# A change to a kernel

A Trainium2 kernel in raw Bass. Each change is traced through the code before it is run; then its result is given, and at the end why.

## The inputs

From the reference program:

~~~python
kernel_name = 'mk_seq_postln_d2_jaxref_r8_f0d519'
~~~

The reference program's inputs, by name, type and shape:

~~~text
L0_attn_x: float32 [4, 1024, 128]
L0_attn_in_proj_w: float32 [772, 128]
L0_attn_conv_w: float32 [512, 4]
L0_attn_conv_b: float32 [512]
L0_attn_dt_bias: float32 [4]
L0_attn_A_log: float32 [4]
L0_attn_D: float32 [4]
L0_attn_norm_w: float32 [256]
L0_attn_out_proj_w: float32 [128, 256]
L0_attn_gate_w: float32 [512, 128]
L0_attn_up_w: float32 [512, 128]
L0_attn_down_w: float32 [128, 512]
L0_attn_mixer_scale: float32 [128]
L0_attn_mlp_scale: float32 [128]
L0_ffn_W: float32 [8, 128, 128]
L0_ffn_b: float32 [8, 128]
L0_ffn_Wg: float32 [8, 128]
L0_ffn_bg: float32 [8]
L1_attn_ln_g: float32 [128]
L1_attn_ln_b: float32 [128]
L1_attn_w_qkv: float32 [128, 384]
L1_attn_b_qkv: float32 [384]
L1_attn_w_rel: float32 [8, 16]
L1_attn_w_out: float32 [128, 128]
L1_attn_b_out: float32 [128]
L1_ffn_w_gate: float32 [128, 8]
L1_ffn_c_fc: float32 [8, 128, 384]
L1_ffn_c_proj: float32 [8, 192, 128]
~~~

## The kernel

This version passes the check below. Parts that the changes do not touch are left out, as marked.

~~~python
from contextlib import ExitStack
import numpy as np
import concourse.bass as bass
from concourse import mybir
F32 = mybir.dt.float32
BF16 = mybir.dt.bfloat16
I32 = mybir.dt.int32
U32 = mybir.dt.uint32
ALU = mybir.AluOpType
ACT = mybir.ActivationFunctionType
AX = mybir.AxisListType
P = 128
# ... lines 13 to 15 left out
NT = L // P
HALF = L // 2
HT = NT // 2
D_INNER = 256
NSTATE = 128
SSM_HEADS = 4
SSM_DIM = D_INNER // SSM_HEADS
TAPS = 4
CONV_TILES = (D_INNER + 2 * NSTATE) // P
# ... lines 25 to 29 left out
HD = D // HEADS
QUAD = 4
# ... lines 32 to 37 left out
OWN_ROWS = len(PARTS) * HD
# ... lines 39 to 41 left out
VSTEP = HD + 1
# ... lines 43 to 57 left out
PROJECTED = [(0, n) for n in range(6)] + [(1, n) for n in range(6)]
CONVOLVED = [i for i, (H, n) in enumerate(PROJECTED) if n < CONV_TILES]
N_PROJ = len(PROJECTED)
N_CONV = len(CONVOLVED)
# ... lines 62 to 74 left out
TURN_NO = {kind_b: i for i, kind_b in enumerate(TURNS)}
# ... lines 76 to 85 left out
def build(nc, t):
    with ExitStack() as ctx:
        def sb(name, shape, dt=F32):
            return ctx.enter_context(nc.sbuf_tensor(name, shape, dt))
# ... lines 90 to 99 left out
        ident = sb("ident", [P, P])
        ident16 = sb("ident16", [P, P], BF16)
        ones = sb("ones", [P, P])
        ones16 = sb("ones16", [P, P], BF16)
        upto = sb("upto", [P, P])
        after = sb("after", [P, P])
# ... lines 106 to 109 left out
        w_in = sb("w_in", [P, 2 * D_INNER + 2 * NSTATE + SSM_HEADS])
        conv_w = sb("conv_w", [P, CONV_TILES, TAPS])
        conv_b = sb("conv_b", [P, CONV_TILES])
        dt_bias = sb("dt_bias", [P, SSM_HEADS])
        a_neg = sb("a_neg", [P, SSM_HEADS])
# ... lines 115 to 130 left out
        w_qkv = sb("w_qkv", [P, 3 * D])
        b_q = sb("b_q", [P, 1])
        b_k = sb("b_k", [P, 1])
        b_v = sb("b_v", [P, D])
        w_proj = sb("w_proj", [P, D])
        b_proj = sb("b_proj", [P, D])
        rel_own = sb("rel_own", [P, 1])
        rel_other = sb("rel_other", [P, 1])
        M_COLS, T_COLS = 16396, 14136
        space = sb("space", [P, M_COLS + T_COLS])
        M, T = space[:, 0:M_COLS], space[:, M_COLS:M_COLS + T_COLS]
        raw = M[:, 0:4108].rearrange("p (f n) -> p f n", f=CONV_TILES)
# ... lines 143 to 152 stand in the diff
        AQ = M[0:SCORE_ROWS + SHIFT_PARTS, 0:8192].bitcast(BF16).rearrange("p (h n) -> p h n", h=HEADS)
        BK = M[0:SCORE_ROWS + SHIFT_PARTS, 8192:16384].bitcast(BF16).rearrange("p (h n) -> p h n", h=HEADS)
        hidT = T[:, 0:4096].rearrange("p (f n) -> p f n", f=HID_TILES)
        junk = T[:, 0:1024].rearrange("p (t d) -> p t d", t=NT)
        x1n = T[:, 2048:3072].rearrange("p (t d) -> p t d", t=NT)
        silu_g = T[:, 4096:5120].rearrange("p (s n) -> p s n", s=2)
        g3T = T[0:3 * E, 5120:5632].bitcast(BF16)
        gT = T[0:E, 5632:6656]
        xs = T[:, 6656:8704].rearrange("p (s n) -> p s n", s=XS_SLOTS)
        qrest = T[:, 1024:2048]
        qf = T[:, 6656:7680]
        kf = T[:, 7680:8704]
# ... lines 165 to 194 left out
        rstd_mix = sb("rstd_mix", [P, NT])
        ss = sb("ss", [P, NT])
        rstd3 = sb("rstd3", [P, NT])
        o_rec = sb("o_rec", [P, HT, QUAD])
        smax = sb("smax", [P, 2, 16])
        shift16 = sb("shift16", [P, SHIFT_PARTS, 16], BF16)
        shiftT = sb("shiftT", [SHIFT_PARTS * 16, P], BF16)
        dtz = sb("dtz", [P, NT, SSM_HEADS])
        dtu = sb("dtu", [P, NT, SSM_HEADS])
        dts = sb("dts", [P, NT, SSM_HEADS])
        dts2 = sb("dts2", [P, NT, SSM_HEADS])
# ... lines 206 to 212 stand in the diff
        hst = sb("hst", [P, 2, SSM_HEADS, SSM_DIM])
        hdec = sb("hdec", [P, SSM_HEADS, SSM_DIM])
        lg = sb("lg", [P, NT, E])
        sc = sb("sc", [P, NT, E])
        red = sb("red", [P, NT])
        top8 = sb("top8", [P, NT, 8])
        idx8 = sb("idx8", [P, NT, 8], U32)
        idxf = sb("idxf", [P, NT, 8])
        pick = sb("pick", [P, TOPK, NT, E])
        pw = sb("pw", [P, TOPK, NT, E])
        gsel = sb("gsel", [P, NT, E])
# ... lines 224 to 239 left out
        def carve(cols):
            place[0] += cols
            assert place[0] <= M_COLS
            return M[:, place[0] - cols:place[0]]
# ... lines 244 to 251 left out
        res = carve(B * NT * TOPK * D).rearrange("p (b t d) -> p b t d", b=B, t=NT)
        fin = carve(B * NT * D).rearrange("p (b t d) -> p b t d", b=B, t=NT)
        fin_mv = carve(4 * NT).rearrange("p (s t k) -> p s t k", s=2, t=NT)
        fin_var = carve(2 * NT).rearrange("p (s t) -> p s t", s=2)
        fin_rstd = carve(2 * NT).rearrange("p (s t) -> p s t", s=2)
        fin_shift = carve(2 * NT).rearrange("p (s t) -> p s t", s=2)
        ex_ids = sb("ex_ids", [P, 2, CAP_TILES], U32)
        ps = ctx.enter_context(nc.psum_tensor("ps", [P, 8, HALF], F32))
        def sem(name):
            return ctx.enter_context(nc.semaphore(name))
        S = type("Stages", (), {n: sem(n) for n in """
# ... lines 263 to 270 stand in the diff
            qk_psum v_psum q_ready k_ready q_part k_part q_rest k_rest v_ready rows_stored v_stored dve_step
            pos_back rows_back0 rows_back1 rows_back2 rows_back3 v_back0 v_back1
            s_psum s_max shift_hi shift_cut shiftT_psum shiftT_sb shift_stored shift_back
            st_psum p_ready pv_done pv_evac pvT_psum o_recip o_ready tbank_free
            oT_psum oT_sb proj_out res_bias x3_kept pick16_ready rank_psum slot_ready row_ids scattered rows_out
            """.split()})
        x_loaded = [sem(f"x_loaded{s}") for s in range(2)]
        v_back = S.v_back0, S.v_back1
        rows_back = S.rows_back0, S.rows_back1, S.rows_back2, S.rows_back3
        ex_loaded = [sem(f"ex_loaded{s}") for s in range(EX_SLOTS)]
        ex_tr, ex_xT_ready, ex_up, ex_silu_ready, ex_hid_ready, ex_down, ex_out_ready, ex_ids_ready, all_scattered = (
# ... lines 282 to 301 left out
        def bank(i):
            return ps[:, i, :]
        def tiles4(i):
            return ps[:, i, :].rearrange("p (t d) -> p t d", t=HT)
        def per_tile(ap):
            return ap.unsqueeze(2).to_broadcast([P, ap.shape[1], D])
# ... lines 308 to 314 left out
        TRB, STUB, SEGB, YB, OUTB = 0, 1, 2, 3, 4
        SB, STB, PVB, TB = 0, 4, 6, 7
        MIX_BANK = OUTB, YB
        def proj_bank(i):
            return OUTB if i % 2 == 0 else YB
# ... lines 320 to 333 left out
        ] + [(d_col[SSM_DIM * (h % 2):SSM_DIM * (h % 2 + 1), h // 2:h // 2 + 1], row(t["D"][h:h + 1], SSM_DIM))
             for h in range(SSM_HEADS)] + [
# ... lines 336 to 347 left out
        LAST_MAMBA = max(s for s, (m, p, q) in enumerate(SLOTS) if m is not None)
        @block.sync
        def _(sp):
# ... lines 351 to 365 left out
            sp.dma_start(expert_in.rearrange("(p c) d -> p c d", p=P),
                         blank[:].unsqueeze(1).to_broadcast([P, E * CAPACITY // P, ROW])).then_inc(S.zero_filled, 16)
# ... lines 368 to 370 left out
            def store_rows(b):
                for s in range(3):
                    sp.wait_ge(S.q_part, 3 * b + s + 1)
                    for n, (qp, kp) in enumerate(PARTS):
# ... lines 375 to 378 left out
                    for n, (qp, kp) in enumerate(PARTS):
# ... lines 380 to 389 left out
            def position_rows():
                sp.wait_ge(S.pos_stored, 2 * 16)
                for n, (qp, kp) in enumerate(PARTS):
                    lo = OWN_ROWS + HD * n
                    sp.dma_start(AQ[lo:lo + HD, :, :], pos_q_parts[qp].unsqueeze(1)
                                 .to_broadcast([HD, HEADS, L])).then_inc(S.pos_back, 16)
                    sp.dma_start(BK[lo:lo + HD, :, :], pos_k_parts[kp]).then_inc(S.pos_back, 16)
                sp.dma_start(BK[SCORE_ROWS:SCORE_ROWS + SHIFT_PARTS].rearrange("p h (r n) -> p (h r) n", n=P),
                             ones16[0:SHIFT_PARTS].unsqueeze(1).to_broadcast([SHIFT_PARTS, HEADS * NT, P])).then_inc(S.pos_back, 16)
            def values_of(b):
                sp.dma_start(v_now[:, b % 2].rearrange("p t n -> p (t n)"), v_rows[b]).then_inc(v_back[b % 2], 16)
            for s, (m, p, q) in enumerate(SLOTS):
# ... lines 402 to 404 left out
                if s == LAST_MAMBA + 1:
                    sp.wait_ge(S.x1_ready, 2 * B)
# ... lines 407 to 461 left out
        def _(pe):
            def transposes(src, dst, done, n=HT):
                for i in range(n):
                    last = nc.tensor.transpose(tile(dst, i), src(i), ident[:])
                last.then_inc(done, 1)
            def tile(a, n):
                return a[:, n * P:(n + 1) * P]
            def mm(out, lhsT, rhs, first=True, last=True):
                return nc.tensor.matmul(out, lhsT, rhs, start=first, stop=last)
            def turned(kind, b):
                return 2 * TURN_NO[kind, b]
            def input_turned(b):
                pe.wait_ge(S.in_norm, 2 * b + 2)
                if b >= 1:
# ... lines 476 to 482 stand in the diff
                pe.wait_ge(S.in_T, 2 * b + 2)
                for i in range(NT):
                    last = mm(bank(TRB)[:, SSM_HEADS * i:SSM_HEADS * i + SSM_HEADS], tile(xinT, i),
                              w_in[:, 768:768 + SSM_HEADS])
                last.then_inc(S.dt_psum, 1)
# ... lines 488 to 494 stand in the diff
                H, n = PROJECTED[i]
                pe.wait_ge(S.in_T, 2 * b + H + 1)
                if i >= 2:
                    pe.wait_ge(S.proj_used, N_PROJ * b + i - 1)
                elif b >= 1:
                    pe.wait_ge(S.x1_ready, 2 * b - 1 + i)
                mm(bank(proj_bank(i)), tile(w_in, (n + 2) % 6), xinT[:, half(H)]).then_inc(S.proj_psum, 1)
            def chunk_front(b, c):
                if c == 0:
                    pe.wait_ge(S.xbc_ready, N_CONV * b + CONV_TILES)
                    pe.wait_ge(S.decay_exp, b + 1)
                if c == HT:
                    pe.wait_ge(S.xbc_ready, N_CONV * b + N_CONV)
                if c >= 1:
                    pe.wait_ge(S.xdt_ready, NT * b + c)
                    pe.wait_ge(S.gm_ready, NT * b + c)
                    pe.wait_ge(S.btok_ready, NT * b + c)
                for i, f in enumerate((0, 1, 2)):
                    nc.tensor.transpose(tile(bank(TRB), i), tile(xbc[:, f], c), ident[:])
                mm(tile(bank(TRB), 3), tile(xbc[:, 2], c), tile(xbc[:, 3], c)).then_inc(S.tr_psum, 1)
# ... lines 515 to 533 stand in the diff
                elif c % 2 == 0:
# ... lines 535 to 547 stand in the diff
                pe.wait_ge(S.sq_ready, HT * b + 2 * H + 2)
# ... lines 549 to 554 stand in the diff
                for i in range(HT):
                    n = H * HT + i
                    for j in range(2):
                        mm(tile(bank(MIX_BANK[H]), i), tile(zg[:, j], n), w_out[:, j], j == 0, j == 1)
                    for j in range(2):
                        last = mm(bank(STUB)[:, n:n + 1], tile(y1[:, j], n), ones[:, 0:1], j == 0, j == 1)
                last.then_inc(S.mix_psum, 1)
            def rows_turned_tail(b):
                for H in range(2):
                    pe.wait_ge(S.normed, 6 * b + 4 + H + 1)
                    if b + 1 < B:
                        pe.wait_ge(*((S.hid_ready, 2 * HID_TILES * (b + 2)), (S.skip_sum, 2 * (b + 2)))[H])
# ... lines 567 to 569 left out
            def qkv(b):
                for i in range(2):
                    for H in range(2):
# ... lines 573 to 578 left out
                        mm(bank(((5, 7), (6, 5))[i][H]), tile(w_qkv, i), xnT[:, half(H)]).then_inc(S.qk_psum, 1)
                for H in range(2):
                    pe.wait_ge(*((S.q_ready, 2 * b + 2), (S.k_ready, 2 * b + 1))[H])
                    for i in range(HT):
                        last = mm(tile(bank((7, 6)[H]), i), tile(xnT, H * HT + i), w_qkv[:, 2 * D:3 * D])
# ... lines 584 to 590 left out
            def hidden(b, n):
# ... lines 592 to 598 left out
                mm(bank(mlp_bank(2 * n)), tile(w_gate, f), xnT[:, half(H)]).then_inc(S.mlp_psum, 1)
                if n >= 1:
                    pe.wait_ge(S.gate_silu, 2 * HID_TILES * b + n)
                mm(bank(mlp_bank(2 * n + 1)), tile(w_up, f), xnT[:, half(H)]).then_inc(S.mlp_psum, 1)
            def down(b, H):
                pe.wait_ge(S.late_ready, N_LATE)
                pe.wait_ge(S.hid_ready, 2 * HID_TILES * b + 2 * HID_TILES - 1 + H)
                for i in range(HT):
                    for f in range(HID_TILES):
                        last = mm(tile(bank(5 + H), i), tile(hidT[:, f], H * HT + i), w_down[:, f], f == 0, f == HID_TILES - 1)
                last.then_inc(S.down_psum, 1)
            def rows_turned_moe(b):
                pe.wait_ge(S.hid_ready, 2 * HID_TILES * (b + 1))
                for H, to in enumerate((7, 5)):
# ... lines 613 to 616 left out
            def route(to, w):
                for i in range(NT):
                    last = mm(bank(to)[:, E * i:E * i + E], tile(xnT, i), w[:])
# ... lines 620 to 626 left out
            def gates_turned(b):
                pe.wait_ge(S.gsel_ready, b + 1)
                for n in range(NT):
                    last = nc.tensor.transpose(bank((7, 5)[n // HT])[0:E, (n % HT) * P:(n % HT + 1) * P], gsel[:, n, :], ident[:])
# ... lines 631 to 636 left out
            def gate_rows(b, k):
# ... lines 638 to 641 left out
                elif k == 1:
# ... lines 643 to 645 left out
                mm(bank(6 + k % 2), pick_rows[:, e, :], g3T[:, half(H)]).then_inc(S.gate_rows, 1)
            def expert_sum(b, k):
                H, e = k // E, k % E
                if e == 0:
# ... lines 650 to 653 left out
                    for i in range(HT):
                        mm(tile(bank(5), i), gT[:, (H * HT + i) * P:(H * HT + i + 1) * P], b_exp[:], i == 0, False)
# ... lines 656 to 658 left out
                for i in range(HT):
                    last = mm(tile(bank(5), i), tile(xs[:, k % XS_SLOTS], i), w_exp[:, e, :], False,
# ... lines 661 to 665 left out
            for m, p, q in SLOTS:
# ... lines 667 to 672 left out
                    rows_turned_mlp(p)
                for n in range(2 * HID_TILES):
                    if p is not None:
                        hidden(p, n)
                    if m is not None:
                        project(m, 4 + n)
                if p is not None:
                    down(p, 0)
                    down(p, 1)
                if m is not None:
                    decay_sums(m)
                    chunk_front(m, 0)
# ... lines 685 to 696 stand in the diff
                            chunk_after(m, c + 1)
                        else:
                            mix_out(m, 0)
                    if p is not None and c == HT:
# ... lines 701 to 708 stand in the diff
                        if c == 1:
                            route0(p)
                        if c == HT:
                            gate_rows(p, 0)
                            gate_rows(p, 1)
                        for k in SUMS_AT.get(c, ()):
                            expert_sum(p, k)
                if m is not None:
                    mix_out(m, 1)
                if p is not None:
                    for k in SUMS_LAST:
                        expert_sum(p, k)
                if m is not None and m + 1 < B:
                    input_turned(m + 1)
            def score_matmul(pair, kh):
# ... lines 724 to 731 left out
                mm(bank(b0 + kh), AQ[0:SCORE_ROWS, head, q0:q0 + P], BK[0:SCORE_ROWS, head, half(kh)]).then_inc(S.s_psum, 1)
# ... lines 733 to 743 left out
            def weight_matmul(unit):
# ... lines 745 to 750 left out
                mm(bank(STB + unit % 2), BK[:, head, kt * P:(kt + 1) * P], AQ[:, head, half(N % 2)]).then_inc(S.st_psum, 1)
            def pv_burst(step):
# ... lines 753 to 759 left out
                for g in range(QUAD):
                    lo = VSTEP * (QUAD * (n // 2) + g)
                    last = mm(bank(PVB)[32 * g:32 * g + 32, :], v_now[:, b % 2, kt, lo:lo + 32],
# ... lines 763 to 771 left out
            def heads_projected(b, H, to):
                pe.wait_ge(S.oT_sb, 2 * b + H + 1)
                for i in range(HT):
                    last = mm(tile(bank(to), i), tile(xnT, H * HT + i), w_proj[:])
# ... lines 776 to 782 left out
            def rank_sums(b, to):
                pe.wait_ge(S.pick16_ready, b + 1)
                m = pick16[:].rearrange("p t e -> p (t e)")
                mm(bank(to)[:, 0:NT * E], before16[:], m)
                mm(bank(to)[:, NT * E:2 * NT * E], ones16[:], m).then_inc(S.rank_psum, 1)
# ... lines 788 to 812 left out
            pe.wait_ge(S.x1_ready, 2 * B)
# ... lines 814 to 857 left out
            def rows_turned(e):
# ... lines 859 to 861 left out
                for i in range(CAP_TILES):
                    last = nc.tensor.transpose(tile(bank(7 * (e % 2)), i), ex_in[:, e % EX_SLOTS, i, 0:D], ident[:])
                last.then_inc(ex_tr, 1)
            def up(e, j):
# ... lines 866 to 869 left out
                for k in range(2):
                    last = mm(bank(1 + 2 * j + k)[0:FFH], cfc[:, e % EX_SLOTS, k * D_GATE + j * FFH:k * D_GATE + (j + 1) * FFH],
                              ex_xT[:, e % 2])
                last.then_inc(ex_up, 1)
            def down1(e):
# ... lines 875 to 878 left out
                for i in range(CAP_TILES):
                    for j in range(2):
                        last = mm(tile(bank(5 + s), i), ex_hid[0:FFH, s, j, i * P:(i + 1) * P], cproj[:, e % EX_SLOTS, j],
# ... lines 882 to 894 left out
        def _(act):
# ... lines 896 to 900 left out
            def xnT_free(kind, b):
# ... lines 902 to 907 left out
                elif kind == "mlp":
                    act.wait_ge(S.mlp_psum, 4 * HID_TILES * (b + 1))
                elif kind == "moe":
# ... lines 911 to 922 left out
                if b >= 1:
                    act.wait_ge(S.in_T_psum, 2 * b)
                    act.wait_ge(S.in_norm, 2 * b)
                squares(xin[:, b % 2], ss_in, S.ss1, xin_n)
            def mixed_squares(b, H):
                act.wait_ge(S.x1_ready, 2 * b + H + 1)
                if b == 0:
                    act.wait_ge(S.parts_cut, 6)
                else:
                    act.wait_ge(S.down_psum, 2 * b)
                    act.wait_ge(S.rstd3_ok, 2 * b - 1 + H)
# ... lines 934 to 941 stand in the diff
            def step_exp(b):
                act.wait_ge(S.dt_abs, b + 1)
                nc.scalar.activation(dtu[:], dts[:], ACT.Exp, scale=-1.0).then_inc(S.dt_u, 1)
            def decays(b):
# ... lines 946 to 952 stand in the diff
                lo = H * HALF
                if i == 0 and b >= 1:
                    act.wait_ge(S.mix_psum, 2 * b)
                    act.wait_ge(S.conv_done, N_CONV * b)
                act.wait_ge(S.proj_psum, N_PROJ * b + i + 1)
                if n < CONV_TILES:
                    nc.scalar.activation(raw[:, n, TAPS - 1 + lo:TAPS - 1 + lo + HALF], bank(proj_bank(i)), ACT.Copy)\
                        .then_inc(S.proj_used, 1)
                else:
                    nc.scalar.activation(zg[:, n - CONV_TILES, half(H)], bank(proj_bank(i)), ACT.Silu).then_inc(S.proj_used, 1)
            def tap(b, j):
                H, f = PROJECTED[CONVOLVED[j]]
                if j == 0:
# ... lines 966 to 972 stand in the diff
                                     scale=conv_w[:, f, 0:1], bias=conv_b[:, f:f + 1]).then_inc(S.tap0, 1)
            def silu_conv(b, j):
                H, f = PROJECTED[CONVOLVED[j]]
                act.wait_ge(S.conv_done, N_CONV * b + j + 1)
                nc.scalar.activation(xbc[:, f, half(H)], xbc[:, f, half(H)], ACT.Silu).then_inc(S.xbc_ready, 1)
            def evac_queries(b):
                for H in range(2):
                    act.wait_ge(S.qk_psum, 4 * b + H + 1)
                    nc.scalar.activation(qf[:, half(H)], bank((5, 7)[H]), ACT.Identity,
                                         scale=float(HD) ** -0.5, bias=b_q[:]).then_inc(S.q_ready, 1)
            def cut_part(b, s):
# ... lines 984 to 996 left out
            def route_exp(nth):
                act.wait_ge(S.route_shift, 2 * nth + 2)
                nc.scalar.activation(sc[:], lg[:], ACT.Exp).then_inc(S.route_exp, 1)
            def evac_gates(b):
                act.wait_ge(S.gT_psum, b + 1)
                for H in range(2):
                    last = nc.scalar.activation(gT[:, half(H)], bank((7, 5)[H])[0:E], ACT.Copy)
                last.then_inc(S.gT_sb, 1)
            def chunk_copy(b, c):
                act.wait_ge(S.tr_psum, NT * b + c + 1)
                act.wait_ge(S.gm_ready, NT * b + c + 1)
                if c >= 2:
                    act.wait_ge(S.stu_psum, (NT - 1) * b + c - 1)
# ... lines 1010 to 1020 stand in the diff
                nc.scalar.activation(y1[:, :, own2], zg[:, :, own2], ACT.Square, scale=float(D_INNER) ** -0.5).then_inc(S.sq_ready, 1)
            input_squares(0)
            act.wait_ge(S.w_early, EARLY_LOADED)
            nc.scalar.activation(a_neg[:], a_neg[:], ACT.Exp).then_inc(S.a_exp, 1)
            act.wait_ge(S.prepared, 1)
            for m, p, q in SLOTS:
                if m is not None:
                    evac_input(m)
                    step_exp(m)
                if p is not None:
                    mixed_squares(p, 1)
# ... lines 1032 to 1040 left out
                    if m is not None:
                        evac_projection(m, 4 + n)
                        if 4 + n in CONVOLVED:
                            tap(m, CONVOLVED.index(4 + n))
                        if n >= 1:
                            silu_conv(m, n - 1)
                if m is not None:
                    silu_conv(m, N_CONV - 1)
                    decays(m)
                    chunk_copy(m, 0)
                if q is not None:
                    act.wait_ge(S.w_late, LATE_LOADED)
# ... lines 1053 to 1060 stand in the diff
                    act.wait_ge(S.w_late, LATE_LOADED)
                    nc.scalar.activation(pick_rows[:].rearrange("k e n -> k (e n)"), pick_in, ACT.Copy).then_inc(S.late_ready, 1)
# ... lines 1063 to 1073 stand in the diff
                        evac_T("moe", p, (7, 5))
                    if p is not None and c == 2:
                        route_exp(p)
                    if q is not None and c < 3:
                        cut_part(q, c)
                    if m is not None and m + 1 < B and c == HT + 1:
                        input_squares(m + 1)
                if m is not None:
                    gated_squares(m, HT - 1)
                    mixed_squares(m, 0)
            def evac_pv(N):
                act.wait_ge(S.pv_done, NT * (N + 1))
# ... lines 1086 to 1121 left out
            for unit in range(32 * HALVES * B):
# ... lines 1123 to 1128 left out
                nc.scalar.activation(prob[:, QUAD * (step % PROB_SETS) + unit % QUAD, :], bank(STB + unit % 2), ACT.Exp)\
# ... lines 1130 to 1175 left out
        def _(pool):
# ... lines 1177 to 1181 left out
            const(g.memset(ident[:], 0.0))
            const(g.memset(upto[:], 1.0))
            const(g.memset(after[:], 1.0))
            const(g.memset(before16[:], 1.0))
            const(g.memset(ident16[:], 0.0))
            const(g.memset(ones[:], 1.0))
# ... lines 1188 to 1193 left out
            const(g.affine_select(out=ident[:], in_=ident[:], compare_op=ALU.not_equal, fill=1.0, **sel))
            const(g.affine_select(out=ident16[:], in_=ident16[:], compare_op=ALU.not_equal, fill=1.0, **sel))
            const(g.affine_select(out=after[:], in_=after[:], compare_op=ALU.is_gt, fill=0.0, **sel))
            flip = dict(channel_multiplier=-1, pattern=[[1, P]], base=0)
            const(g.affine_select(out=upto[:], in_=upto[:], compare_op=ALU.is_ge, fill=0.0, **flip))
# ... lines 1199 to 1217 left out
                    pool.wait_ge(S.in_norm, 2 * b)
                inverse_root(ss_in[:], RMS_EPS, rstd_in[:], S.ss1, NT * b + NT, S.rstd_in_ok, b + 1)
            def mix_root(b, H):
                if b >= 1:
                    pool.wait_ge(S.x1_ready, 2 * b - 1 + H)
                inverse_root(mix_sq[:, own(H)], 1e-5, rstd_mix[:, own(H)], S.mix_var, 2 * b + H + 1, S.mix_rstd, 2 * b + H + 1)
            def mlp_root(b, H):
                if b >= 1:
                    pool.wait_ge(S.xn3, 2 * b - 1 + H)
                inverse_root(ss[:, own(H)], RMS_EPS, rstd3[:, own(H)], S.ss3, NT * b + HT * (H + 1), S.rstd3_ok, 2 * b + H + 1)
            def norm_root(kind, nth, H):
# ... lines 1229 to 1237 stand in the diff
                                av[:, c].unsqueeze(2).to_broadcast([P, SSM_HEADS, P]), ALU.mult).then_inc(S.aU_ready, 1)
            def chunk_decays(b, c):
                pool.wait_ge(S.decay_exp, b + 1)
                pool.wait_ge(S.xdt_ready, NT * b + c + 1)
                if c >= 2:
                    pool.wait_ge(S.stu_psum, (NT - 1) * b + c - 1)
                g.tensor_tensor(xw[:, c % 2], xdt[:, c % 2],
                                decay[:, 0, c].unsqueeze(2).to_broadcast([P, SSM_HEADS, SSM_DIM]),
                                ALU.mult).then_inc(S.xw_ready, 1)
                pool.wait_ge(S.h_ready, NT * b + c + 1)
                g.tensor_tensor(hdec[:], hst[:, c % 2],
                                decay[:, 1, c].unsqueeze(2).to_broadcast([P, SSM_HEADS, SSM_DIM]),
                                ALU.mult).then_inc(S.hdec_ready, 1)
            def skip_rows(b):
                pool.wait_ge(S.x1_ready, 2 * b + 2)
# ... lines 1253 to 1257 left out
            for m, p, q in SLOTS:
                if p is not None:
                    mlp_root(p, 1)
                if m is not None:
                    decays_so_far(m, 0)
                    decays_so_far(m, 1)
                    if m >= 1:
                        pool.wait_ge(S.y_psum, NT * m)
                    g.memset(hst[:, 0], 0.0).then_inc(S.h_ready, 1)
# ... lines 1267 to 1291 left out
            def bias_rows(b):
                pool.wait_ge(S.normed, 6 * b + 6)
                g.tensor_tensor(kept(b), kept(b), b_proj[:].unsqueeze(1).to_broadcast([P, NT, D]), ALU.add).then_inc(S.res_bias, 1)
# ... lines 1295 to 1336 left out
        def _(dve):
# ... lines 1338 to 1365 left out
            def late_preparations():
# ... lines 1367 to 1371 left out
                v.tensor_tensor(w_down[:], w_down[:], mlp_row[:].unsqueeze(1).to_broadcast([P, HID_TILES, D]), ALU.mult)\
# ... lines 1373 to 1400 left out
            def route_logits(nth, at, bias):
                dve.wait_ge(S.route_psum, nth + 1)
                src = bank(at)[:, 0:NT * E].rearrange("p (t e) -> p t e", t=NT)
                if bias is not None:
                    v.tensor_tensor(lg[:], src, bias[:].unsqueeze(1).to_broadcast([P, NT, E]), ALU.add).then_inc(S.route_shift, 1)
# ... lines 1406 to 1408 left out
            def route_shift(nth):
                mine.link(v.tensor_reduce(red[:], lg[:], AX.X, ALU.max))
                v.tensor_tensor(lg[:], lg[:], red[:].unsqueeze(2).to_broadcast([P, NT, E]), ALU.subtract).then_inc(S.route_shift, 1)
            def route_shares(nth):
# ... lines 1413 to 1415 left out
                mine.link(v.tensor_tensor(lg[:], sc[:], red[:].unsqueeze(2).to_broadcast([P, NT, E]), ALU.mult))
# ... lines 1417 to 1424 left out
            def route_picks():
                mine.link(v.tensor_copy(idxf[:], idx8[:]))
                for k in range(TOPK):
                    last = mine.mark(v.tensor_tensor(pick[:, k], iota_e[:].unsqueeze(1).to_broadcast([P, NT, E]),
                                                     idxf[:, :, k:k + 1].to_broadcast([P, NT, E]), ALU.is_equal))
# ... lines 1430 to 1437 left out
            def step_sizes(b):
                dve.wait_ge(S.dt_psum, b + 1)
                if b >= 1:
                    dve.wait_ge(S.cum_psum, b)
                    dve.wait_ge(S.aU_ready, NT * b)
                mine.link(v.tensor_tensor(dtz[:], bank(TRB)[:, 0:32].rearrange("p (t h) -> p t h", t=NT),
                                          dt_bias[:].unsqueeze(1).to_broadcast([P, NT, SSM_HEADS]), ALU.add))
# ... lines 1445 to 1456 left out
                v.tensor_tensor(av[:], dt[:], a_neg[:].unsqueeze(1).to_broadcast([P, NT, SSM_HEADS]), ALU.mult)\
                    .then_inc(S.a_ready, 1)
            def convolve(b, j):
                H, f = PROJECTED[CONVOLVED[j]]
                dve.wait_ge(S.tap0, N_CONV * b + j + 1)
                lo = H * HALF
                out = xbc[:, f, lo:lo + HALF]
                for k in range(1, TAPS):
                    ins = v.scalar_tensor_tensor(out, raw[:, f, lo + k:lo + k + HALF], conv_w[:, f, k:k + 1], out,
# ... lines 1466 to 1470 left out
            def chunk_inputs(b, c):
                dve.wait_ge(S.tr_psum, NT * b + c + 1)
                if c >= 2:
                    dve.wait_ge(S.y_psum, NT * b + c - 1)
                    dve.wait_ge(S.xw_ready, (NT - 1) * b + c - 1)
                elif b >= 1:
                    dve.wait_ge(S.y_psum, NT * b)
                v.tensor_tensor(xdt[:, c % 2], bank(TRB)[:, 0:D_INNER].rearrange("p (h d) -> p h d", h=SSM_HEADS),
                                dt[:, c].unsqueeze(2).to_broadcast([P, SSM_HEADS, SSM_DIM]), ALU.mult)\
                    .then_inc(S.xdt_ready, 1)
                v.tensor_tensor(Gm[:, c % 2], bank(TRB)[:, 3 * P:4 * P], upto[:], ALU.mult).then_inc(S.gm_ready, 1)
            def chunk_carry(b, c):
                dve.wait_ge(S.hdec_ready, (NT - 1) * b + c + 1)
                dve.wait_ge(S.stu_psum, (NT - 1) * b + c + 1)
# ... lines 1485 to 1500 stand in the diff
                if pair == 0:
                    dve.wait_ge(S.xbc_ready, N_CONV * b + N_CONV)
                    dve.wait_ge(S.proj_used, N_PROJ * b + N_PROJ)
                cols = slice(2 * P * pair, 2 * P * pair + 2 * P)
                for j in range(2):
                    v.scalar_tensor_tensor(y1[:, j, cols], xbc[:, j, cols], d_col[:, j:j + 1],
                                           bank(YB)[:, 2 * P * j:2 * P * j + 2 * P], ALU.mult, ALU.add).then_inc(S.y_used, 1)
                dve.wait_ge(S.y_used, NT * b + 2 * pair + 2)
                v.tensor_tensor(zg[:, :, cols], zg[:, :, cols], y1[:, :, cols], ALU.mult).then_inc(S.gated, 1)
            def mix_variance(b, H):
                dve.wait_ge(S.mix_psum, 2 * b + H + 1)
                v.tensor_copy(mix_sq[:, own(H)], bank(STUB)[:, H * HT:H * HT + HT]).then_inc(S.mix_var, 1)
            def mix_norm(b, H):
                dve.wait_ge(S.mix_rstd, 2 * b + H + 1)
# ... lines 1515 to 1517 left out
                for i in range(HT):
# ... lines 1519 to 1523 left out
                    else:
                        ins.then_inc(S.x1_ready, 1)
# ... lines 1526 to 1543 left out
            def gate_parts(b):
                for k in range(TOPK):
                    last = mine.mark(v.tensor_tensor(pw[:, k], pick[:, k], top8[:, :, k:k + 1].to_broadcast([P, NT, E]), ALU.mult))
# ... lines 1547 to 1585 left out
            def evac_values(b, H):
# ... lines 1587 to 1591 left out
                v.tensor_tensor(out, tiles4((7, 6)[H]).rearrange("p t (h d) -> p t h d", h=HEADS),
                                b_v[:].rearrange("p (h d) -> p h d", h=HEADS).unsqueeze(1)
                                .to_broadcast([P, HT, HEADS, HD]), ALU.add).then_inc(S.v_ready, 1)
# ... lines 1595 to 1610 left out
            for m, p, q in SLOTS:
# ... lines 1612 to 1627 left out
                    if p is not None:
                        hidden(p, n)
                    if q is not None and n == 2:
                        for H in range(2):
                            tail_norm(q, H)
                if p is not None:
                    for H in range(2):
                        skip_sum(p, H)
                if m is not None:
                    chunk_inputs(m, 0)
                if q is not None:
                    for H in range(2):
# ... lines 1640 to 1646 stand in the diff
                if m == 0:
# ... lines 1648 to 1659 stand in the diff
                    if m == 0:
                        position_parts(c)
                    if p is not None:
                        if c == 0:
                            for H in range(2):
                                normalise(xa, x2, H, 0, 6 * p + H)
                        if c == 1:
                            route_logits(p, 6, b_route0)
                            route_shift(p)
                        if c == 2:
                            route_shares(p)
                            route_best(range(NT))
                        if c == HT - 1:
                            route_which(range(NT))
                            route_picks()
# ... lines 1675 to 1689 stand in the diff
                    for k in SUMS_LAST:
                        expert_step(p, k)
                if m is not None:
                    mix_norm(m, 0)
                    mix_variance(m, 1)
                if p is not None:
                    expert_added(p, 1)
                if m is not None:
                    mix_norm(m, 1)
            def pair_max(pair):
                N, i = pair // 16, pair % 16
                dve.wait_ge(S.s_psum, 2 * pair + 2)
# ... lines 1702 to 1717 left out
            def outputs(N):
# ... lines 1719 to 1727 left out
                v.tensor_tensor(out, o4[:, :, :, 0:HD], o_rec[:].unsqueeze(3).to_broadcast([P, HT, QUAD, HD]),
# ... lines 1729 to 1914 left out
~~~

## The check

Each version is built for the chip and then run in the instruction-level simulator with its race detector on. The run must end, and the outputs must be finite and agree with the reference within bounds. A version can fail by a data race, a semaphore race, a deadlock, NaN or inf, wrong values, a read of memory that it has not written, or a refusal by the build. The simulator fills memory that was never written with NaN and refuses most reads of bytes that still belong to an earlier tile.

## Change 1, to the kernel above

~~~diff
--- before.py
+++ after.py
@@ -143,10 +143,10 @@
         y1 = raw[:, 0:2, TAPS - 1:TAPS - 1 + L]
         xbc = M[:, 4108:8204].rearrange("p (f n) -> p f n", f=CONV_TILES)
         zg = M[:, 8204:10252].rearrange("p (j n) -> p j n", j=2)
-        xinT = M[:, 10252:11276]
-        EL = M[:, 10252:12300].rearrange("p (s k h n) -> p s k h n", s=2, k=2, h=SSM_HEADS)
+        EL = M[:, 10252:11276].rearrange("p (s h n) -> p s h n", s=2, h=SSM_HEADS)
+        ytok = M[:, 11276:11788].rearrange("p (s h n) -> p s h n", s=2, h=SSM_HEADS)
         Wm = M[:, 12300:13324].rearrange("p (s h n) -> p s h n", s=2, h=SSM_HEADS)
-        Cs = M[:, 13324:14348].rearrange("p (s h n) -> p s h n", s=2, h=SSM_HEADS)
+        xinT = M[:, 13324:14348]
         xdt = M[:, 14348:14860].rearrange("p (s h n) -> p s h n", s=2, h=SSM_HEADS)
         xw = M[:, 14860:15372].rearrange("p (s h n) -> p s h n", s=2, h=SSM_HEADS)
         xin_n = M[:, 15372:16396].rearrange("p (t d) -> p t d", t=NT)
@@ -206,7 +206,7 @@
         dtp = sb("dtp", [P, NT, SSM_HEADS])
         dt = sb("dt", [P, NT, SSM_HEADS])
         av = sb("av", [P, NT, SSM_HEADS])
-        decay = sb("decay", [P, 2, NT, SSM_HEADS])
+        decay = sb("decay", [P, 3, NT, SSM_HEADS])
         aU = sb("aU", [P, 2, SSM_HEADS, P])
         Gm = sb("Gm", [P, 2, P])
         btok = sb("btok", [P, 2, NSTATE])
@@ -263,8 +263,8 @@
             consts prep prepared a_exp w_early w_late late_ready pos_loaded pos_stored parts_cut zero_rows zero_filled v_blank
             ss1 rstd_in_ok in_norm in_T_psum in_T dt_psum dt_abs dt_u a_ready cum_psum decay_exp
             proj_psum proj_used tap0 conv_done xbc_ready
-            aU_ready tr_psum xdt_ready btok_ready gm_ready seg_psum l_ready cs_ready w_ready
-            y_psum stu_psum h_ready hdec_ready xw_ready y_used gated sq_ready mix_psum mix_var mix_rstd x1_ready
+            aU_ready tr_psum xdt_ready btok_ready gm_ready seg_psum l_ready yt_ready w_ready
+            y_psum stu_psum yi_psum h_ready hdec_ready xw_ready y_used gated sq_ready mix_psum mix_var mix_rstd x1_ready
             ss3 rstd3_ok xn3 xT_psum xnT_ready mlp_psum gate_silu hid_ready down_psum res_sum skip_sum
             ln_var ln_rstd eps_added normed route_psum route_shift route_exp
             gsel_ready g3_ready gT_psum gT_sb g3T_psum g3T_sb gate_rows xs_ready xs_used moe_added
@@ -476,7 +476,7 @@
                     pe.wait_ge(S.xdt_ready, NT * b)
                     pe.wait_ge(S.gm_ready, NT * b)
                     pe.wait_ge(S.btok_ready, NT * b)
-                    pe.wait_ge(S.l_ready, 2 * NT * b)
+                    pe.wait_ge(S.l_ready, NT * b)
                 for H, to in enumerate((TRB, SEGB)):
                     transposes(lambda i: xin_n[:, H * HT + i, :], bank(to), S.in_T_psum)
             def step_sizes(b):
@@ -488,7 +488,7 @@
             def decay_sums(b):
                 pe.wait_ge(S.a_ready, b + 1)
                 a32 = av[:].rearrange("p c h -> p (c h)")
-                for i, m in enumerate((after, ones)):
+                for i, m in enumerate((after, ones, upto)):
                     last = mm(bank(TRB)[:, 32 * i:32 * i + 32], m[:], a32)
                 last.then_inc(S.cum_psum, 1)
             def project(b, i):
@@ -515,19 +515,22 @@
             def chunk_after(b, c):
                 pe.wait_ge(S.aU_ready, NT * b + c + 1)
                 if c >= 1:
-                    pe.wait_ge(S.l_ready, 2 * (NT * b + c))
+                    pe.wait_ge(S.l_ready, NT * b + c)
                 mm(bank(SEGB), after[:], aU[:, c % 2].rearrange("p h n -> p (h n)")).then_inc(S.seg_psum, 1)
-            def chunk_spread(b, c):
-                pe.wait_ge(S.l_ready, 2 * (NT * b + c) + 1)
-                mm(bank(SEGB), ones[:], aU[:, c % 2].rearrange("p h n -> p (h n)")).then_inc(S.seg_psum, 1)
             def chunk_state(b, c):
-                if c == 0 and b >= 1:
-                    pe.wait_ge(S.mix_var, 2 * b)
                 pe.wait_ge(S.xw_ready, (NT - 1) * b + c + 1)
                 pe.wait_ge(S.btok_ready, NT * b + c + 1)
                 pe.wait_ge(S.h_ready, NT * b + c + 1)
                 mm(bank(STUB)[:, 0:D_INNER], btok[:, c % 2], xw[:, c % 2].rearrange("p h d -> p (h d)"))\
                     .then_inc(S.stu_psum, 1)
+            def chunk_carried(b, c):
+                pe.wait_ge(S.h_ready, NT * b + c + 1)
+                if b + c > 0:
+                    pe.wait_ge(S.yt_ready, NT * b + c)
+                if c == 0 and b >= 1:
+                    pe.wait_ge(S.mix_var, 2 * b)
+                mm(bank(STUB)[:, D_INNER:2 * D_INNER], tile(xbc[:, 3], c), hst[:, c % 2].rearrange("p h d -> p (h d)"))\
+                    .then_inc(S.yi_psum, 1)
             def chunk_out(b, c):
                 if c == 0:
                     pe.wait_ge(S.proj_used, N_PROJ * b + N_PROJ)
@@ -535,13 +538,12 @@
                     pe.wait_ge(S.y_used, NT * b + c)
                 pe.wait_ge(S.xdt_ready, NT * b + c + 1)
                 pe.wait_ge(S.w_ready, NT * b + c + 1)
-                pe.wait_ge(S.cs_ready, NT * b + c + 1)
-                pe.wait_ge(S.h_ready, NT * b + c + 1)
-                for h in range(SSM_HEADS):
-                    lo = SSM_DIM * (h % 2)
-                    out = tile(bank(YB), 2 * (h // 2) + c % 2)[lo:lo + SSM_DIM]
-                    mm(out, xdt[:, c % 2, h], Wm[:, c % 2, h], True, False)
-                    last = mm(out, hst[:, c % 2, h], Cs[:, c % 2, h], False, True)
+                pe.wait_ge(S.yt_ready, NT * b + c + 1)
+                for j in range(2):
+                    out = tile(bank(YB), 2 * j + c % 2)
+                    for h in range(2):
+                        mm(out[SSM_DIM * h:SSM_DIM * h + SSM_DIM], xdt[:, c % 2, 2 * j + h], Wm[:, c % 2, 2 * j + h], True, False)
+                    last = mm(out, ytok[:, c % 2, 2 * j:2 * j + 2].rearrange("p h d -> p (h d)"), ident[:], False, True)
                 last.then_inc(S.y_psum, 1)
             def mix_out(b, H):
                 pe.wait_ge(S.gated, HT * b + 2 * H + 2)
@@ -549,6 +551,7 @@
                 if H == 0:
                     pe.wait_ge(S.late_ready, N_LATE)
                     pe.wait_ge(S.h_ready, NT * b + NT)
+                    pe.wait_ge(S.yt_ready, NT * b + NT)
                 else:
                     pe.wait_ge(S.y_used, NT * b + NT)
                     pe.wait_ge(S.mix_var, 2 * b + 1)
@@ -685,12 +688,10 @@
                     chunk_after(m, 0)
                 if q is not None:
                     rows_turned_tail(q)
-                if m is not None:
-                    chunk_spread(m, 0)
-                if q is not None:
                     qkv(q)
                 for c in range(NT):
                     if m is not None:
+                        chunk_carried(m, c)
                         if c < NT - 1:
                             chunk_state(m, c)
                             chunk_front(m, c + 1)
@@ -701,8 +702,6 @@
                         gates_turned(p)
                     if m is not None:
                         chunk_out(m, c)
-                        if c < NT - 1:
-                            chunk_spread(m, c + 1)
                     if p is not None:
                         if c == 0:
                             rows_turned_moe(p)
@@ -934,8 +933,7 @@
                 squares(x1[:, own(H)], ss[:, own(H)], S.ss3, junk[:, own(H)])
             def evac_input(b):
                 if b >= 1:
-                    act.wait_ge(S.w_ready, NT * b - 1)
-                    act.wait_ge(S.cs_ready, NT * b - 1)
+                    act.wait_ge(S.proj_psum, N_PROJ * b)
                 for H, at in enumerate((TRB, SEGB)):
                     act.wait_ge(S.in_T_psum, 2 * b + H + 1)
                     nc.scalar.activation(xinT[:, half(H)], bank(at), ACT.Copy).then_inc(S.in_T, 1)
@@ -946,7 +944,8 @@
                 act.wait_ge(S.cum_psum, b + 1)
                 if b >= 1:
                     act.wait_ge(S.hdec_ready, (NT - 1) * b)
-                nc.scalar.activation(decay[:].rearrange("p s c h -> p (s c h)"), bank(TRB)[:, 0:64], ACT.Exp)\
+                    act.wait_ge(S.yt_ready, NT * b)
+                nc.scalar.activation(decay[:].rearrange("p s c h -> p (s c h)"), bank(TRB)[:, 0:96], ACT.Exp)\
                     .then_inc(S.decay_exp, 1)
             def evac_projection(b, i):
                 H, n = PROJECTED[i]
@@ -966,7 +965,7 @@
                     act.wait_ge(S.consts, N_CONSTS)
                     if b >= 1:
                         act.wait_ge(S.y_used, NT * b)
-                        act.wait_ge(S.cs_ready, NT * b)
+                        act.wait_ge(S.yi_psum, NT * b)
                         act.wait_ge(S.tr_psum, NT * b)
                 act.wait_ge(S.proj_used, N_PROJ * b + CONVOLVED[j] + 1)
                 nc.scalar.activation(xbc[:, f, half(H)], raw[:, f, H * HALF:(H + 1) * HALF], ACT.Identity,
@@ -1010,11 +1009,11 @@
                 elif b >= 1:
                     act.wait_ge(S.stu_psum, (NT - 1) * b)
                 nc.scalar.activation(btok[:, c % 2], bank(TRB)[:, 2 * P:3 * P], ACT.Copy).then_inc(S.btok_ready, 1)
-            def chunk_exp(b, c, k):
-                act.wait_ge(S.seg_psum, 2 * (NT * b + c) + k + 1)
+            def chunk_exp(b, c):
+                act.wait_ge(S.seg_psum, NT * b + c + 1)
                 if c >= 2:
-                    act.wait_ge(*((S.w_ready, NT * b + c - 1), (S.cs_ready, NT * b + c - 1))[k])
-                nc.scalar.activation(EL[:, c % 2, k].rearrange("p h n -> p (h n)"), bank(SEGB), ACT.Exp).then_inc(S.l_ready, 1)
+                    act.wait_ge(S.w_ready, NT * b + c - 1)
+                nc.scalar.activation(EL[:, c % 2].rearrange("p h n -> p (h n)"), bank(SEGB), ACT.Exp).then_inc(S.l_ready, 1)
             def gated_squares(b, pair):
                 act.wait_ge(S.gated, HT * b + pair + 1)
                 own2 = slice(2 * P * pair, 2 * P * pair + 2 * P)
@@ -1053,8 +1052,7 @@
                     act.wait_ge(S.late_ready, N_LATE)
                     evac_T("tail", q, (7, 6), scale=ln_g[:], bias=ln_b[:])
                 if m is not None:
-                    chunk_exp(m, 0, 0)
-                    chunk_exp(m, 0, 1)
+                    chunk_exp(m, 0)
                 if q is not None:
                     evac_queries(q)
                 if m == 0:
@@ -1063,11 +1061,9 @@
                 for c in range(NT):
                     if m is not None and c < NT - 1:
                         chunk_copy(m, c + 1)
-                        chunk_exp(m, c + 1, 0)
+                        chunk_exp(m, c + 1)
                     if p is not None and c == HT:
                         evac_gates(p)
-                    if m is not None and c < NT - 1:
-                        chunk_exp(m, c + 1, 1)
                     if m is not None and c in (2, 4, 6):
                         gated_squares(m, c // 2 - 1)
                     if p is not None and c == 0:
@@ -1229,9 +1225,9 @@
                 inverse_root(mv[:, kind, own(H), 1], LN_EPS, rstd[:, kind, own(H)], S.ln_var, nth + 1, S.ln_rstd, nth + 1)
             def decays_so_far(b, c):
                 if c >= 2:
-                    pool.wait_ge(S.seg_psum, 2 * (NT * b + c) - 2)
+                    pool.wait_ge(S.seg_psum, NT * b + c - 1)
                 elif b >= 1:
-                    pool.wait_ge(S.seg_psum, 2 * NT * b)
+                    pool.wait_ge(S.seg_psum, NT * b)
                 if c == 0:
                     pool.wait_ge(S.a_ready, b + 1)
                 g.tensor_tensor(aU[:, c % 2], upto[:].unsqueeze(1).to_broadcast([P, SSM_HEADS, P]),
@@ -1485,16 +1481,20 @@
                 v.tensor_tensor(hst[:, (c + 1) % 2].rearrange("p h d -> p (h d)"), hdec[:].rearrange("p h d -> p (h d)"),
                                 bank(STUB)[:, 0:D_INNER], ALU.add).then_inc(S.h_ready, 1)
             def chunk_weights(b, c):
-                dve.wait_ge(S.l_ready, 2 * (NT * b + c) + 1)
+                dve.wait_ge(S.l_ready, NT * b + c + 1)
                 dve.wait_ge(S.gm_ready, NT * b + c + 1)
-                v.tensor_tensor(Wm[:, c % 2], EL[:, c % 2, 0], Gm[:, c % 2].unsqueeze(1).to_broadcast([P, SSM_HEADS, P]),
+                v.tensor_tensor(Wm[:, c % 2], EL[:, c % 2], Gm[:, c % 2].unsqueeze(1).to_broadcast([P, SSM_HEADS, P]),
                                 ALU.mult).then_inc(S.w_ready, 1)
-            def chunk_outer(b, c):
-                dve.wait_ge(S.l_ready, 2 * (NT * b + c) + 2)
-                if c == HT:
-                    dve.wait_ge(S.xbc_ready, N_CONV * b + N_CONV)
-                v.tensor_tensor(Cs[:, c % 2], xbc[:, 3, c * P:(c + 1) * P].unsqueeze(1).to_broadcast([P, SSM_HEADS, P]),
-                                EL[:, c % 2, 1], ALU.mult).then_inc(S.cs_ready, 1)
+            def chunk_scaled(b, c):
+                dve.wait_ge(S.yi_psum, NT * b + c + 1)
+                if c == 0:
+                    dve.wait_ge(S.decay_exp, b + 1)
+                if c >= 2:
+                    dve.wait_ge(S.y_psum, NT * b + c - 1)
+                elif b >= 1:
+                    dve.wait_ge(S.y_psum, NT * b)
+                v.tensor_tensor(ytok[:, c % 2], bank(STUB)[:, D_INNER:2 * D_INNER].rearrange("p (h d) -> p h d", h=SSM_HEADS),
+                                decay[:, 2, c].unsqueeze(2).to_broadcast([P, SSM_HEADS, SSM_DIM]), ALU.mult).then_inc(S.yt_ready, 1)
             def gate(b, pair):
                 dve.wait_ge(S.w_late, LATE_LOADED)
                 dve.wait_ge(S.y_psum, NT * b + 2 * pair + 2)
@@ -1640,7 +1640,6 @@
                         evac_keys(q, H)
                 if m is not None:
                     chunk_weights(m, 0)
-                    chunk_outer(m, 0)
                 if q is not None:
                     for H in range(2):
                         evac_values(q, H)
@@ -1648,12 +1647,12 @@
                     late_preparations()
                 for c in range(NT):
                     if m is not None and c < NT - 1:
+                        chunk_carry(m, c)
+                        chunk_scaled(m, c)
                         chunk_inputs(m, c + 1)
-                        chunk_carry(m, c)
                         chunk_weights(m, c + 1)
-                        if c < HT:
-                            chunk_outer(m, c + 1)
                     if m is not None and c == NT - 1:
+                        chunk_scaled(m, c)
                         mix_variance(m, 0)
                         if m + 1 < B:
                             input_norm(m + 1)
@@ -1675,15 +1674,11 @@
                             gate_parts(p)
                         if c == HT:
                             evac_parts(p)
-                    if m is not None and c == HT:
-                        chunk_outer(m, c + 1)
                     if p is not None:
                         for k in SUMS_AT.get(c, ()):
                             expert_step(p, k)
                     if q is not None and c < 2:
                         cut_rest(q, c)
-                    if m is not None and HT < c < NT - 1:
-                        chunk_outer(m, c + 1)
                     if m is not None and c % 2 == 1:
                         gate(m, c // 2)
                 if p is not None:
~~~

### Trace

1. The hunks, in order.
- Views of M: EL shrinks to 10252:11276, ytok is new at 11276:11788, xinT moves to 13324:14348, and Cs goes.
- decay grows from 2 to 3 planes.
- Semaphores: cs_ready goes; yt_ready and yi_psum are new.
- PE input_turned: the l_ready target becomes `NT * b`.
- PE decay_sums: a third matmul with `upto`, TRB columns 64:96.
- PE: chunk_spread goes; chunk_state loses its mix_var wait; chunk_carried is new, writing STUB 256:512.
- PE chunk_out: the state term comes from ytok times ident; mix_out(0) also waits on yt_ready. The PE slot loop is reordered.
- ACT: waits of evac_input, decays and tap; chunk_exp runs once per chunk.
- Pool: seg_psum targets.
- DVE: chunk_outer goes, chunk_scaled is new, and chunk_carry moves ahead of chunk_inputs.

2. The algebra. Old term: hst^T times C scaled by exp(`ones`^T aU). With aU[k,h,l] = upto[k,l]·a[k,h], that exponent is the sum of a[k,h] for k ≤ l. The `flip` select keeps l − k ≥ 0, so upto^T a32 gives the same inclusive sum with token l on the partition. Plane 2 occupies columns 64:96 in order (c h), and `"p s c h -> p (s c h)"` over 0:96 matches `(after, ones, upto)`. The matmul of `tile(xbc[:, 3], c)` [state, token] with hst [state, 256] gives [token, h d]. Scaling by `decay[:, 2, c]` per token and head is therefore the old factor, moved outside. Values agree.

3. chunk_out. lhsT `ytok[:, c % 2, 2 * j:2 * j + 2]` is [token, 128] and rhs is ident, so out is ytok transposed, rows 64h+d for heads 2j and 2j+1. This matches the rows of the two xdt matmuls. Does the accumulation survive in YB? The h=0 matmul starts on partitions 0:64, clearing and setting bits in quadrants 0 and 1; h=1 does the same in quadrants 2 and 3. The third matmul has start False and finds all 128 columns set in all four quadrants, so it adds. The Trainium skill's PSUM page makes the clear cover the whole bank on the written quadrants. j=1 therefore clears j=0's bits, but only after j=0 is finished, and its data stays. The next chunk does likewise. Closed.

4. STUB, bank 1, now has two halves; can PE write while DVE reads? PE iteration c: carried(c) then state(c). DVE: carry(c) waits `S.stu_psum, (NT - 1) * b + c + 1`, so its read begins after both writes, then scaled(c) reads. PE carried(c+1) waits h_ready NT·b+c+2 (carry(c) done) and yt_ready NT·b+c+1 (scaled(c) done). At c=0, b=0: only h_ready 1, from the memset. At c=4, b=0: h_ready 5, yt_ready 4. At c=7: no state; scaled(7) raises yt_ready to 8, and mix_out(0) waits `S.yt_ready, NT * b + NT` before writing columns 0:4. mix_out(1) waits mix_var 2b+1. For b=1, carried(0) waits mix_var 2 and yt_ready 8 before state(0), so the wait removed from chunk_state is replaced by an earlier instruction of the same queue. No bank overlap.

5. hst. carry(c) writes slot (c+1)%2, last read as chunk c−1's slot by carried(c−1) and by Pool's hdec. carry(c) waits stu_psum c+1, and state(c) is later on PE than carried(c−1), where the tensor page has matmuls completing in program order. hdec_ready c+1 covers Pool. The memset for b ≥ 1 waits y_psum NT·m, behind every carried. Safe.

6. ytok. scaled(c) overwrites slot c%2; its reader is chunk_out(c−2), whose y_psum count is NT·b+c−1, exactly the wait. c=0 and 1 at b ≥ 1 wait NT·b. At b=0 these are first writes, and chunk_out(c) waits yt_ready NT·b+c+1 before reading. decay plane 2 is awaited by `S.decay_exp, b + 1`; its overwrite in decays waits yt_ready NT·b as well as hdec_ready. Closed in both directions.

7. xinT at 13324:14348. Cs is gone, and of the printed views only AQ and BK overlap it. SP waits `S.x1_ready, 2 * B` at slot LAST_MAMBA + 1; the body of the SP slot loop is left out. Its own overwrite waits `S.proj_psum, N_PROJ * b`, and the dt matmuls precede the projections on PE. TRB and SEGB sources are still guarded by in_T_psum.

8. EL. The chunk_exp(c) wait `NT * b + c - 1` on w_ready means weights(c−2) is done. What about c=0 and 1 at b=1, now that evac_input no longer waits on w_ready? chunk_exp(1,0) waits seg_psum 9. PE issues that after chunk_out(0,7), which waited w_ready 8. So both slots are free.

9. SEGB and aU. after(c) waits l_ready NT·b+c, i.e. exp(c−1) has read SEGB; seven more follow the first, so the count is 8 per b, agreeing with input_turned's `NT * b`. aU slot c%2 is reused once seg_psum reaches NT·b+c−1, chunk c−2's only read of it. c=0 or 1 at b ≥ 1 waits NT·b. Counts agree.

10. xbc. carried reads xbc[:,3]. chunk_front(0) has already waited for the first four convolved tiles, and chunk_front(4), issued at iteration 3, for all eight; carried(4) comes after it. The next tap waits yi_psum NT·b, replacing cs_ready. Closed.

11. Deadlock: does carry(c) ahead of inputs(c+1) make a cycle? Trip 0. PE carried(0) needs the memset; state(0) needs xw 1 (Pool, from inputs(0)) and btok 1; front(1) needs xdt, gm and btok 1; after(1) needs l_ready 1. DVE carry(0) needs hdec 1 and stu 1; scaled(0) needs yi 1; inputs(1) needs tr_psum 2; weights(1) needs l_ready 2 from exp(1). chunk_out(0) needs w_ready 1 and yt_ready 1. All are forward.
Trip 4: scaled(4) needs y_psum 3 and inputs(5) needs y_psum 4, i.e. chunk_out(3), issued before carried(4). chunk_out(4) needs y_used 4, from gate(1) at DVE iteration 3, which needed y_psum 4.
Trip 7: carried(7) needs h_ready 8 from carry(6). mix_out(0) needs gated 4 from pairs 0 and 1, and yt_ready 8 from scaled(7), which DVE issues before mix_variance. Then chunk_out(7) and gate(3) follow.
Pool's inner loop is left out, but chunk_decays(c) needs decay_exp, inputs(c), from c = 2 on state(c−2), and carry(c−1) (at c = 0 the memset), and decays_so_far's seg_psum target is met earlier on PE than before.

12. qkv(q) now directly follows rows_turned_tail on PE; it needs ACT's queries after exp(0) and DVE's keys, all ahead of the chunk loop. evac_gates after exp(c+1) matches PE, where gates_turned precedes chunk_out(4). No cycle appears.

13. Wm and xdt. weights(c+1) has no y_psum wait of its own, but inputs(c+1) stands directly before it on DVE with `S.y_psum, NT * b + c - 1` in its own index, covering chunk_out(c−1). Unharmed by the reorder.

14. Legality. chunk_scaled has one PSUM input and one SBUF input, both starting at partition 0, and writes fp32 to SBUF. The yi output is 256 fp32 columns inside one bank. decay adds 128 bytes per partition, while M stays 16396 columns. The operands are allowed.

15. Forecast: no fault found. The riskiest new access is carried's write into STUB beside DVE's reads of the same bank. It is closed by carried's waits on h_ready and yt_ready, and by chunk_carry's wait on stu_psum. Remaining risk lies in the left-out Pool loop and in any unseen user of the moved columns. The version should pass.

Verdict before the run: it passes the check (chance of passing: 88 in 100).

### Result

The version passed the check. It also gave the right result on a Trainium2 chip.

## Why change 1 passed

A near version failed with a data race:

~~~text
PsumBankConflict: PSUM bank conflict (core 0): DVE READ(ps) and the earlier PE WRITE(ps) both use PSUM bank 1, partitions 0-31, and nothing orders them: the earlier instruction is PE instruction #38 and engine DVE is only synchronized with PE instructions through #37.
Prior Instruction I-503 :  PE Matmult wait:S[h_ready]>=1 out=[dt.float32@ps_set+768:[[4096, 128], [1, 256]]] in=[dt.float32@hst_set:[[512, 128], [1, 256]], dt.float32@space_set+7180:[[30532, 128], [1, 128]]] start_tensor_calc=True stop_tensor_calc=True tile_size=(128, 128) tile_position=(0, 0)  update:S[yi_psum]++1
[cut]
~~~

From that version to this one:

~~~diff
--- before.py
+++ after.py
@@ -519,15 +519,15 @@
                 mm(bank(SEGB), after[:], aU[:, c % 2].rearrange("p h n -> p (h n)")).then_inc(S.seg_psum, 1)
             def chunk_state(b, c):
-                if c == 0 and b >= 1:
-                    pe.wait_ge(S.mix_var, 2 * b)
                 pe.wait_ge(S.xw_ready, (NT - 1) * b + c + 1)
                 pe.wait_ge(S.btok_ready, NT * b + c + 1)
                 pe.wait_ge(S.h_ready, NT * b + c + 1)
-                if b + c > 0:
-                    pe.wait_ge(S.yt_ready, NT * b + c)
                 mm(bank(STUB)[:, 0:D_INNER], btok[:, c % 2], xw[:, c % 2].rearrange("p h d -> p (h d)"))\
                     .then_inc(S.stu_psum, 1)
             def chunk_carried(b, c):
                 pe.wait_ge(S.h_ready, NT * b + c + 1)
+                if b + c > 0:
+                    pe.wait_ge(S.yt_ready, NT * b + c)
+                if c == 0 and b >= 1:
+                    pe.wait_ge(S.mix_var, 2 * b)
                 mm(bank(STUB)[:, D_INNER:2 * D_INNER], tile(xbc[:, 3], c), hst[:, c % 2].rearrange("p h d -> p (h d)"))\
                     .then_inc(S.yi_psum, 1)
@@ -692,8 +692,7 @@
                 for c in range(NT):
                     if m is not None:
+                        chunk_carried(m, c)
                         if c < NT - 1:
                             chunk_state(m, c)
-                        chunk_carried(m, c)
-                        if c < NT - 1:
                             chunk_front(m, c + 1)
                             chunk_after(m, c + 1)
~~~

PSUM bank 1 (`STUB`) is now used in two halves: PE writes `bank(STUB)[:, 0:D_INNER]` in `chunk_state` and `bank(STUB)[:, D_INNER:2 * D_INNER]` in `chunk_carried`, while DVE reads both. Disjoint columns do not help: the Trainium skill's PSUM page has two engines collide by bank and 32-partition quadrant.

For c below 7, `chunk_carried(m, c)` precedes `chunk_state(m, c)`. The tensor page has matmuls complete in program order, so `dve.wait_ge(S.stu_psum, (NT - 1) * b + c + 1)` in `chunk_carry` covers both writes. The next trip opens with `chunk_carried`, whose `h_ready` and `yt_ready` waits hold PE until DVE has finished `chunk_carry(c)` and `chunk_scaled(c)`. At c = 7 there is no state matmul, and `yi_psum` alone guards the read.

The near version issued state first. Its `stu_psum` then said nothing of the carried matmul behind it. The message shows this: I-503, PE #38, writes `ps_set+768` (bank 1, column 256) and updates `yi_psum`, while DVE is synchronised only through #37. `S[h_ready]>=1` places it at b = 0, c = 0. The DVE read is likely that of `chunk_carry`, since `chunk_scaled` waits on `yi_psum`. The passing order also moves the `yt_ready` and `mix_var` waits to the matmul that now comes first.

The trace in hindsight. Step 4 decided it: `stu_psum` follows both bank 1 writes, and the next carried matmul waits on `h_ready` and `yt_ready`.

Step 7 is false in "only AQ and BK overlap it". `AQ` takes columns 0 to 8192 of `M`, so it cannot reach 13324:14348; of these two only `BK`, 8192:16384, does.

Step 11 is false in "mix_out(0) needs gated 4". `HT * b + 2 * H + 2` with b = 0, H = 0 is 2, one increment each from pairs 0 and 1. The order found is unaffected.

Steps 7 and 11 leaned on left-out lines, the SP slot loop and Pool's inner loop. The simulator pass settles the doubts there for the checker, and the correct chip result is reported separately.

To carry over. When a change puts a second matmul output into a PSUM bank that another engine already reads, check that what the reading engine has waited on by then covers the last of the bank's pending PE writes, for example a semaphore raised by that write, by a later matmul, or by an engine that had itself waited for one of these, and that the next write waits for every reader.
